# A change to a kernel

A Trainium2 kernel in raw Bass. Each change is traced through the code before it is run; then its result is given, and at the end why.

## The inputs

The reference program's inputs, by name, type and shape:

~~~text
x: float32 [6250, 48]
src: int32 [200000]
dst: int32 [200000]
edge_attr_16: float32 [200000, 16]
edge_attr_40: float32 [200000, 40]
edge_weight: float32 [200000]
node_type_119: int32 [6250]
node_vec: float32 [6250]
L0_gnn_Wq: float32 [4, 48, 48]
L0_gnn_gq: float32 [4, 48]
L0_gnn_bq: float32 [4, 48]
L0_gnn_Wk: float32 [4, 48, 48]
L0_gnn_gk: float32 [4, 48]
L0_gnn_bk: float32 [4, 48]
L0_gnn_Wm: float32 [4, 48, 48]
L0_gnn_Wu: float32 [4, 96, 48]
L0_gnn_go: float32 [4, 48]
L0_gnn_bo: float32 [4, 48]
L0_gnn_F1W: float32 [40, 48]
L0_gnn_F1b: float32 [48]
L0_gnn_F2W: float32 [48, 48]
L0_gnn_F2b: float32 [48]
L0_gnn_gn: float32 [48]
L0_gnn_bn: float32 [48]
L0_gnn_emb: float32 [119, 32]
L0_gnn_adapt: float32 [32, 32]
L1_gnn_W1: float32 [112, 128]
L1_gnn_b1: float32 [128]
L1_gnn_W2: float32 [128, 128]
L1_gnn_b2: float32 [128]
L1_gnn_W3: float32 [128, 48]
L1_gnn_b3: float32 [48]
~~~

## The kernel

This version passes the check below. Parts that the changes do not touch are left out, as marked.

~~~python
from contextlib import ExitStack
import numpy as np
import concourse.bass as bass
from concourse import mybir
F32, I32, BF16 = mybir.dt.float32, mybir.dt.int32, mybir.dt.bfloat16
ALU = mybir.AluOpType
ACT = mybir.ActivationFunctionType
F8 = mybir.dt.float8e4
AX = mybir.AxisListType.X
P = 128
N = 6250
E = 200000
P = 128
N = 6250
E = 200000
NT = -(-N // P)
NP = NT * P
J = 1564
EP = P * J
SORT_J = 2048
# ... lines 21 to 27 left out
C = 34
CHUNKS = J // C
PAIRS = CHUNKS // 2
F = 48
RBF = 40
EF = 16
G = 32
HID = 128
# ... lines 36 to 45 left out
GR = 4
W = P * GR
# ... lines 48 to 55 left out
CHR = 2
HCH = 4
KROW = F + 4
EX = 6
# ... lines 60 to 71 left out
        self.eng, self.sem, self.n, self.base = eng, sem, 0, 0
    def step(self, ins):
        ins.then_inc(self.sem, 1)
        self.n += 1
# ... lines 76 to 80 left out
def column(ap):
    return ap.rearrange("(n a) -> n a", a=1)
class Bitonic:
    def __init__(self, nc, ident, buf, turned, s_ready, s_turned):
        self.nc, self.ident, self.buf, self.turned = nc, ident, buf, turned
# ... lines 86 to 143 left out
def sort_dst(nc, i, k):
    with ExitStack() as ctx:
        ph = Phase(nc, ctx, "sortdst")
        sb, sem = ph.sb, ph.sem
# ... lines 148 to 150 left out
        turned = ph.ps("turned", [P, SORT_J])
# ... lines 152 to 157 left out
        def _(pool):
            nc.gpsimd.iota(prow[:], [[0, 1]], base=0, channel_multiplier=1).then_inc(s_pos, 1)
# ... lines 160 to 166 left out
        def _(act):
# ... lines 168 to 171 left out
            act.dma_start(raw.bitcast(I32)[0:E, EF:], column(i["src"]), allow_slow_non_contiguous=True).then_inc(s_records, 16)
# ... lines 173 to 186 left out
def edge_keys(nc, i, k):
    rows_full, rest = E // J, E % J
    with ExitStack() as ctx:
        ph = Phase(nc, ctx, "keys")
        sb, sem = ph.sb, ph.sem
        both = sb("both", [P, 2, SORT_J], I32)
        ints = [both[:, o, 0:J] for o in range(2)]
        buf = [both[:, o, :].bitcast(F32) for o in range(2)]
        loc = [sb("sloc", [P, J]), sb("dloc", [P, J])]
        blk = [sb("sblk", [P, J]), sb("dblk", [P, J])]
# ... lines 197 to 220 left out
        attr = sb("attr", [P, C * RBF])
        zeros = sb("zeros", [P, C // 2 * F])
# ... lines 223 to 228 stand in the diff
             "s_pad", "s_in", "s_prev", "s_iota", "s_step", "s_gidx", "s_falls", "s_total", "s_key", "s_key0", "s_keyed", "s_spare", "s_sort", "s_zero",
             "s_out", "s_ready", "s_turned", "s_hist", "s_num", "s_flat", "s_mm", "s_mmc", "s_staged", "s_turn", "s_loc", "s_perm", "s_tail"))
        s_attr, s_inv, s_cnt = sem("s_attr"), sem("s_inv"), sem("s_cnt")
        s_lanes = [sem(f"s_lanes{b}") for b in range(2)]
        s_rows, s_put, s_stored, s_hot = ([sem(f"{n}{b}") for b in range(2)] for n in ("s_rows", "s_put", "s_stored", "s_hot"))
        hot = [[work[:, (b * 2 + o) * 850:(b * 2 + o) * 850 + C * NT // 2].bitcast(BF16).rearrange("p (c t) -> p c t", t=NT)
                for o in range(2)] for b in range(2)]
        HC = C // 2
        lane_hot = [both[:, b, 0:HC * P // 2].bitcast(BF16).rearrange("p (c l) -> p c l", l=P) for b in range(2)]
        block_hot = [both[:, b, HC * P // 2:HC * (P + NT) // 2 + 1].bitcast(BF16)[:, 0:HC * NT].rearrange("p (c t) -> p c t", t=NT) for b in range(2)]
        net = Bitonic(nc, k.ident, buf, turned, s_ready, s_turned)
# ... lines 240 to 243 left out
        def _(pool):
# ... lines 245 to 253 left out
            g.iota(gran[:], [[UT * P, 4], [1, P]], base=0, channel_multiplier=P, allow_small_or_imprecise_dtypes=True).then_inc(s_iota, 1)
# ... lines 255 to 293 left out
        def _(act):
# ... lines 295 to 300 left out
            def load(n):
                there = bass.ds(n * (C * RBF), C * RBF)
                act.dma_start(attr[0:112, :], attr_in[0:112, there]).then_inc(s_attr, 16)
                act.dma_start(attr[112:rows_full, :], attr_in[112:rows_full, there]).then_inc(s_attr, 16)
                act.dma_start(attr[rows_full:P, :], attr_tail[:, there]).then_inc(s_attr, 16)
            def fill(n, b, t):
                here = bass.ds(n * C, C)
# ... lines 308 to 311 left out
                nc.scalar.activation(rows[b][:, :, 0:RBF], attr[:].rearrange("p (c w) -> p c w", w=RBF), ACT.Copy).then_inc(s_put[b], 1)
# ... lines 313 to 330 left out
        def _(pe):
# ... lines 332 to 334 left out
            with pe.Fori(0, PAIRS) as n:
                for b in range(2):
                    pe.wait_ge(s_hot[b], n + 1)
# ... lines 338 to 341 left out
            t.transpose(small[0:NT, 0:NT], num[0][0:NT, :], k.ident[0:NT, 0:NT]).then_inc(s_mm, 1)
# ... lines 343 to 346 left out
            t.transpose(small[0:NT, 128:128 + NT], base[1][0:NT, 0:NT], k.ident[0:NT, 0:NT]).then_inc(s_mm, 1)
# ... lines 348 to 352 left out
            t.matmul(small[0:1, 448:448 + NT], final_b[0:NT, :], k.ident[0:NT, 0:NT], start=True, stop=True).then_inc(s_mm, 1)
# ... lines 354 to 369 left out
            t.transpose(small[0:NT, 128:128 + NT], base[0][0:NT, 0:NT], k.ident[0:NT, 0:NT]).then_inc(s_mm, 1)
# ... lines 371 to 378 left out
            with pe.Fori(0, CHUNKS) as n:
                for b in range(2):
                    pe.wait_ge(s_lanes[b], n + 1)
# ... lines 382 to 385 left out
        def _(dve):
# ... lines 387 to 401 left out
            v.memset(zeros[:], 0.0)
            v.memset(pad[:], 0.0)
# ... lines 404 to 409 stand in the diff
                ch.done(v.tensor_scalar(loc[o][:], kf[:], float(-(NT // 2)), 1.0 / NT, ALU.add, ALU.mult))
                ch.done(v.tensor_scalar(loc[o][:], loc[o][:], ROUND, -ROUND, ALU.add, ALU.add))
                ch.done(v.scalar_tensor_tensor(out=blk[o][:], in0=loc[o][:], scalar=float(-NT), in1=kf[:], op0=ALU.mult, op1=ALU.add))
# ... lines 413 to 416 left out
            ch.done(v.scalar_tensor_tensor(out=kf[:], in0=blk[0][:], scalar=float(KB), in1=blk[1][:], op0=ALU.mult, op1=ALU.add))
# ... lines 418 to 432 left out
            n0 = ch.n
            with dve.Fori(0, PAIRS) as t:
# ... lines 435 to 442 stand in the diff
            ch.n, ch.base = n0 + 2 * PAIRS, 0
            ch.done(v.tensor_scalar(num[0][0:1, 0:1], num[0][0:1, 0:1], float(E - EP), None, ALU.add))
# ... lines 445 to 542 left out
            for q in range(4):
# ... lines 544 to 546 left out
                for half in (slice(0, P // 2), slice(P // 2, P)):
                    ch.done(v.tensor_tensor(under, rows_of(level[0:UT, :], P // 2), bc(k.iota[0:UT, half], KB), ALU.is_le))
                    ch.done(v.tensor_tensor(under, under, rows_of(jump[0:UT, :], P // 2), ALU.mult))
# ... lines 550 to 554 left out
            ch.done(v.tensor_scalar(whole, wide[:, 0:NS], float(NS * P), None, ALU.min))
            ch.step(v.tensor_scalar(part, whole, P - 1, None, ALU.bitwise_and))
            ch.done(v.tensor_scalar(k.origin[:], whole, 7, None, ALU.logical_shift_right))
            ch.done(v.tensor_scalar(part, part, float(NS + 1), None, ALU.mult))
            ch.done(v.tensor_tensor(k.origin[:], k.origin[:], part, ALU.add))
            ch.done(v.memset(k.count[0][:], 0.0))
            n0 = ch.n
            with dve.Fori(0, CHUNKS) as t:
# ... lines 563 to 570 stand in the diff
            ch.n, ch.base = n0 + 2 * CHUNKS, 0
def bc(ap, n):
    return ap.unsqueeze(2).to_broadcast([ap.shape[0], ap.shape[1], n])
def rows_of(ap, n):
    return ap.unsqueeze(1).to_broadcast([ap.shape[0], n, ap.shape[1]])
# ... lines 576 to 580 left out
class Phase:
    def __init__(self, nc, ctx, tag):
        self.nc, self.ctx, self.tag, self.sems = nc, ctx, tag, []
    def sb(self, name, shape, dt=F32):
        return self.ctx.enter_context(self.nc.sbuf_tensor(f"{self.tag}_{name}", shape, dt))
    def ps(self, name, shape, dt=F32):
        return self.ctx.enter_context(self.nc.psum_tensor(f"{self.tag}_{name}", shape, dt))
    def sem(self, name):
        s = self.ctx.enter_context(self.nc.semaphore(f"{self.tag}_{name}"))
        self.sems.append(s)
        return s
# ... lines 592 to 627 left out
class Projector:
    def __init__(self, ph, ident):
        self.nc, self.ident = ph.nc, ident
# ... lines 631 to 633 left out
        self.s_t, self.s_tc, self.s_p, self.s_pc = (ph.sem(n) for n in ("s_turned", "s_turned_copied", "s_product", "s_product_copied"))
        self.npe = self.nact = self.ndve = 0
    def pe(self, pe, src, K, w, M):
        n0, groups = self.npe, NT // GRP
        for g in range(groups + 1):
            if g < groups:
                i = n0 + g
                if i >= 2:
                    pe.wait_ge(self.s_tc, i - 1)
# ... lines 643 to 645 left out
            if g >= 1:
                i = n0 + g - 1
                pe.wait_ge(self.s_tc, i + 1)
# ... lines 649 to 654 left out
    def act(self, act, K):
        for i in range(self.nact, self.nact + NT // GRP):
# ... lines 657 to 659 left out
            self.nc.scalar.activation(self.st[i % 2][0:K], self.pst[i % 2][0:K], ACT.Copy).then_inc(self.s_tc, 1)
# ... lines 661 to 685 left out
    def dve(self, dve, ch, x, out, gain=None, bias=None):
# ... lines 687 to 700 left out
def constants(nc, k):
    with ExitStack() as ctx:
        ph = Phase(nc, ctx, "const")
# ... lines 704 to 706 left out
        def _(pool):
            g = nc.gpsimd
            g.iota(k.iota[:], [[1, P]], base=0, channel_multiplier=0, allow_small_or_imprecise_dtypes=True)
            g.iota(k.rowstart[:], [[0, 1]], base=0, channel_multiplier=J, allow_small_or_imprecise_dtypes=True).then_inc(s_i, 1)
            g.memset(k.ones[:], 1.0)
            g.memset(k.ident[:], 0.0).then_inc(s, 1)
# ... lines 713 to 715 left out
            g.affine_select(out=k.ident[:], in_=k.ident[:], compare_op=ALU.not_equal, fill=1.0, base=0, pattern=[[-1, P]], channel_multiplier=1).then_inc(s_id, 1)
# ... lines 717 to 719 left out
        def _(dve):
            dve.wait_ge(s_id, 1)
            nc.vector.tensor_copy(k.identb[:], k.ident[:])
            nc.vector.tensor_scalar(k.far[:], k.ident[:], FAR_OFF, None, ALU.mult).then_inc(s_i, 1)
# ... lines 724 to 730 left out
        ins = nc.vector.tensor_tensor_scan(out[:, :, f], keep, val[:, :, f], before[:, f:f + 1], ALU.mult, ALU.add)
# ... lines 732 to 743 left out
def node_inputs(nc, k, i):
    with ExitStack() as ctx:
        ph = Phase(nc, ctx, "nodes")
        emb, embT, adapt = ph.sb("emb", [P, G]), ph.sb("embT", [G, P]), ph.sb("adapt", [G, G])
        both = ph.sb("both", [P, 2 * G])
# ... lines 749 to 754 left out
        ps = ph.ps("ps", [P, 512])
        s_in, s_zero, s_step, s_t, s_tc, s_m, s_both, s_z, s_tab, s_out, s_low, s_log = (
            ph.sem(n) for n in ("s_in", "s_zero", "s_step", "s_t", "s_tc", "s_m", "s_both", "s_z", "s_tab", "s_out", "s_low", "s_log"))
# ... lines 758 to 774 left out
        def _(pe):
            pe.wait_ge(s_in, NIN)
            nc.tensor.transpose(ps[0:G, 0:P], emb[:], k.ident[:]).then_inc(s_t, 1)
            pe.wait_ge(s_tc, 1)
            nc.tensor.matmul(ps[:, P:P + G], embT[:], adapt[:], start=True, stop=True).then_inc(s_m, 1)
# ... lines 780 to 791 left out
        def _(dve):
# ... lines 793 to 799 left out
            dve.sem_inc(s_tc, 1)
# ... lines 801 to 814 left out
def edge_pass(nc, k, i):
    COL = CHR * GR
    X, AD, MU, WT, SL, DL = RBF, RBF + F, RBF + F + G, RBF + TAB0, RBF + TAB0 + 1, RBF + TAB0 + 2
    CHN, TURN, RW = NS // CHR, 4, F + 2
    LOOPS = CHN // TURN
    with ExitStack() as ctx:
        ph = Phase(nc, ctx, "edges")
        two = range(2)
        perm_now = ph.sb("perm_now", [P, TURN, COL], I32)
        rows = [ph.sb(f"rows{b}", [P, COL, REC]) for b in range(TURN)]
        attr = [ph.sb(f"attr{b}", [P, CHR, GR * RBF]) for b in two]
        wt = [ph.sb(f"wt{b}", [P, COL]) for b in two]
        sl = [ph.sb(f"sl{b}", [P, CHR, GR], BF16) for b in two]
        row = [ph.sb(f"row{b}", [P, CHR, W], BF16) for b in two]
        oht = [ph.sb(f"oht{b}", [P, CHR, W // 2], BF16) for b in two]
        oht8 = [oht[b][:].bitcast(F8) for b in two]
        table = [ph.sb(f"table{b}", [P, CHR, 3, G], BF16) for b in two]
        lane = ph.sb("lane", [P, 1])
        hot_s = [ph.sb(f"hot_s{b}", [P, CHR, GR * P // 2], BF16) for b in two]
        hot_s8 = [hot_s[b][:].bitcast(F8).rearrange("p u (c l) -> p (u c) l", c=GR) for b in two]
        gate = [ph.sb(f"gate{b}", [P, COL, F]) for b in two]
        val, rest = ph.sb("val", [P, COL, RW]), ph.sb("rest", [P, COL, RW])
        val3 = [ph.sb(f"val3{b}", [P, COL, 3, RW], BF16) for b in two]
# ... lines 838 to 847 stand in the diff
        (s_w, s_ones, s_step, s_now, s_lane, s_attr, s_taken, s_seen, s_sl, s_slk, s_dl, s_table, s_t, s_tc, s_1, s_1a, s_2, s_2c, s_arg, s_cos,
         s_eq, s_exp, s_dot, s_val, s_seg, s_ev, s_row) = (ph.sem(n) for n in (
             "s_w", "s_ones", "s_step", "s_now", "s_lane", "s_attr", "s_taken", "s_seen", "s_sl", "s_slk", "s_dl", "s_table", "s_t", "s_tc", "s_1", "s_1a",
# ... lines 851 to 867 left out
        def _(pool):
            g = nc.gpsimd
            g.iota(lane[:], [[0, 1]], base=0, channel_multiplier=1, allow_small_or_imprecise_dtypes=True).then_inc(s_lane, 1)
            def step(n, s, t):
                p, b = s % 2, s
                if live(n, 0):
                    pool.wait_ge(s_now, n + 1)
                    after(pool, s_taken, n - 3)
                    after(pool, s_seen, n - 3)
                    pool.sem_inc(s_pool_turn, 1)
                    for c in range(COL):
                        gather(nc, rows[b][:, c, :], k.raw, perm_now[:, b, c:c + 1]).then_inc(s_rows[b], 16)
            steps(pool, step, 0)
# ... lines 881 to 890 stand in the diff
                    at = bass.ds(n * CHR, CHR)
                    sp.wait_ge(s_sl, n + 1)
                    sp.sem_inc(s_sp_turn, 1)
                    sp.dma_start(k.sloc_a.rearrange("u (p c) -> p u c", p=P)[:, at, :], sl[p][:]).then_inc(s_slk, 16)
                    sp.wait_ge(s_attr, n + 1)
                    sp.sem_inc(s_sp_turn, 1)
                    sp.dma_start(k.ea.rearrange("(p u) w -> p u w", p=P)[:, at, :], attr[p][:]).then_inc(s_kept[p], 16)
                    sp.dma_start(k.weights[:, bass.ds(n * COL, COL)], wt[p][:]).then_inc(s_kept[p], 16)
                    sp.wait_ge(s_slk, (n + 1) * 16)
                    sp.sem_inc(s_sp_turn, 1)
                    after(sp, s_eq, n - 1)
                    sp.sem_inc(s_sp_turn, 1)
                    sp.dma_start(row[p][:], k.sloc_a.rearrange("(a u) w -> a u w", a=1)[:, at, :].to_broadcast([P, CHR, W])).then_inc(s_row, 16)
                if live(n, 1):
                    sp.wait_ge(s_eq, n)
                    sp.sem_inc(s_sp_turn, 1)
                    sp.dma_start(k.oht_s.rearrange("(p u) w -> p u w", p=P)[:, bass.ds((n - 1) * CHR, CHR), :], oht[1 - p][:]).then_inc(s_ohk[1 - p], 16)
                if live(n, 2):
                    sp.wait_ge(s_val, n - 1)
                    sp.sem_inc(s_sp_turn, 1)
                    sp.dma_start(k.hot_s.rearrange("(p u) w -> p u w", p=P)[:, bass.ds((n - 2) * CHR, CHR), :], hot_s[p][:]).then_inc(s_hsk[p], 16)
# ... lines 912 to 917 left out
                sp.wait_ge(s_ohk[b], 16 * (CHN // 2))
                sp.wait_ge(s_hsk[b], 16 * (CHN // 2))
# ... lines 920 to 942 stand in the diff
                    after(pe, s_dot, n - 1)
                    pe.sem_inc(s_pe_turn, 1)
                    for u in range(CHR):
                        for c in range(GR):
                            for j in range(3):
                                ins = mm(ps_e[:, u, c * G:(c + 1) * G], oht8[1 - p][:, u, c::GR], table[1 - p][:, u, j, :], start=(j == 0), stop=(j == 2))
                    ins.then_inc(s_exp, 1)
# ... lines 950 to 958 stand in the diff
                    pe.sem_inc(s_pe_turn, 1)
                    for u in range(CHR):
                        for c in range(GR):
                            ins = mm(ps_s[:, u * (3 * RW):(u + 1) * (3 * RW)], hot_s8[p][:, u * GR + c, :], val3[p][:, u * GR + c].rearrange("p j w -> p (j w)"),
                                     start=(c == 0), stop=(c == GR - 1))
                    ins.then_inc(s_seg, 1)
            steps(pe, step, 2)
# ... lines 966 to 972 stand in the diff
                    act.wait_ge(s_dl, n)
                    act.sem_inc(s_taken, 1)
                    after(act, s_exp, n - 2)
                    for u in range(CHR):
                        block_i = act.value_load(k.irow[0:1, bass.ds((n - 1) * CHR + u, 1)], min_val=0, max_val=NT - 1)
# ... lines 978 to 984 stand in the diff
                if live(n, 0):
                    act.wait_ge(s_rows[b], (t + 1) * (16 * COL))
                    after(act, s_kept[p], halves(s, t) * 32)
                    after(act, s_t, n - 1)
                    a(wt[p][:], rows[b][:, :, WT], ACT.Copy)
                    a(attr[p][:].rearrange("p u (c w) -> p (u c) w", w=RBF), rows[b][:, :, 0:RBF], ACT.Copy).then_inc(s_attr, 1)
# ... lines 991 to 997 stand in the diff
            steps(act, step, 2)
        @block.vector
        def _(dve):
            v = nc.vector
            ch = Chain(dve, s_step)
# ... lines 1003 to 1008 stand in the diff
            def list_rows(n, b):
                v.tensor_copy(perm_now[:, b], k.perm[:, bass.ds(n * COL, COL)]).then_inc(s_now, 1)
            for b in range(3):
                list_rows(b, b)
            def step(n, s, t):
                p = s % 2
                st = n * CHR
                if live(n, 0):
                    list_rows(n + 3, (s + 3) % TURN)
                if live(n, 0):
                    r = rows[s]
                    dve.wait_ge(s_rows[s], (t + 1) * (16 * COL))
# ... lines 1021 to 1030 left out
                if live(n, 1):
# ... lines 1032 to 1035 left out
                    v.tensor_scalar(oht8[o], row[o][:], lane[:], None, ALU.is_equal, saturate=False).then_inc(s_eq, 1)
                if live(n, 3):
                    dve.wait_ge(s_seg, n - 2)
                    v.tensor_reduce(k.parts[:, bass.ds((n - 3) * (CHR * RW), CHR * RW)].rearrange("p (u w) -> p u w", u=CHR),
                                    ps_s[:, 0:CHR * 3 * RW].rearrange("p (u j w) -> p u w j", u=CHR, j=3), AX, ALU.add).then_inc(s_ev, 1)
                if live(n, 1):
                    r, o = rows[(s - 1) % TURN], 1 - p
                    dve.wait_ge(s_exp, n)
                    v.tensor_tensor(dot[:].rearrange("p (u c) g -> p u c g", u=CHR), ps_e.rearrange("p u (c g) -> p u c g", g=G),
                                    r[:, :, AD:AD + G].rearrange("p (u c) g -> p u c g", u=CHR), ALU.mult).then_inc(s_dot, 1)
# ... lines 1046 to 1051 left out
                    ch.done(v.tensor_tensor(gate[o][:], gate[o][:], bc(wgt[:], F), ALU.add))
                    ch.step(v.tensor_tensor(cw[o][:], cw[o][:], r[:, :, MU], ALU.mult))
                    ch.step(v.tensor_tensor(gate[o][:], gate[o][:], r[:, :, X:X + F], ALU.mult))
# ... lines 1055 to 1061 stand in the diff
                    split(v, ch, val[:], [val3[o][:, :, j, :] for j in range(3)], rest[:])
                    dve.sem_inc(s_val, 1)
# ... lines 1064 to 1075 left out
def dst_hots(nc, k):
    HALF = NS // (2 * HCH)
    with ExitStack() as ctx:
        ph = Phase(nc, ctx, "hots")
        two = range(2)
# ... lines 1081 to 1087 left out
        lanes, s_taken, s_listed = ph.sb("lanes", [P, NS, GR], BF16), ph.sem("s_taken"), ph.sem("s_listed")
        block = ph.block()
        @block.gpsimd
        def _(pool):
            nc.gpsimd.iota(lane[:], [[0, 1]], base=0, channel_multiplier=1, allow_small_or_imprecise_dtypes=True).then_inc(s_lane, 1)
            for n in range(2 * HALF):
                after(pool, s_taken, n - 1)
                for u in range(n * HCH, (n + 1) * HCH):
                    gather(nc, lanes[:, u, :], k.dloc_a, k.origin[:, u:u + 1]).then_inc(s_got[n % 2], 16)
        @block.scalar
        def _(act):
            def put(n, b, t):
# ... lines 1100 to 1102 left out
                act.dma_start(k.dloc_b.rearrange("(u p) c -> p u c", p=P)[:, at, :], lanes[:, at, :]).then_inc(s_put[b], 16)
# ... lines 1104 to 1117 left out
            act.dma_start(k.lanes_d, lanes[:].rearrange("p u c -> p (u c)")).then_inc(s_listed, 16)
# ... lines 1119 to 1142 left out
        def _(dve):
# ... lines 1144 to 1147 left out
            with dve.Fori(0, HALF) as t:
                for b in two:
                    dve.wait_ge(s_kept[b], (t + 1) * 16)
                    for u in range(HCH):
                        dve.wait_ge(s_bro, (t * 2 + b) * HCH + u + 2)
                        dve.sem_inc(s_dve_turn, 1)
                        v.tensor_scalar(oht8[b][:, u, :], ps_b[u][:], lane[:], None, ALU.is_equal, saturate=False).then_inc(s_eq, 1)
def combine(nc, k, width, softmax, tag, keep_u, erow):
    with ExitStack() as ctx:
        ph = Phase(nc, ctx, tag)
# ... lines 1158 to 1205 left out
def after_first(nc, k, i):
    with ExitStack() as ctx:
        ph = Phase(nc, ctx, "afterfirst")
        norm = Norm(ph)
        gain, bias = ph.sb("gain", [P, F]), ph.sb("bias", [P, F])
        tot, t1 = ph.sb("tot", [P, NT]), ph.sb("t1", [P, NT, F])
        s_step, s_w = ph.sem("s_step"), ph.sem("s_w")
        block = ph.block()
        @block.sync
        def _(sp):
            sp.dma_start(gain[:], i["L0_gnn_gn"].partition_broadcast(P)).then_inc(s_w, 16)
            sp.dma_start(bias[:], i["L0_gnn_bn"].partition_broadcast(P)).then_inc(s_w, 16)
# ... lines 1218 to 1231 left out
def layer_tables(nc, k, i, layer):
    with ExitStack() as ctx:
        ph = Phase(nc, ctx, "tables")
# ... lines 1235 to 1241 left out
        s_w, s_step, s_wt, s_wtc, s_ready, s_q = (ph.sem(n) for n in ("s_w", "s_step", "s_wt", "s_wtc", "s_ready", "s_q"))
        of = lambda name: i[f"L0_gnn_{name}"][bass.ds(layer, 1)]
        line = lambda name: of(name).to_broadcast([P, F])
        with nc.Block() as block:
# ... lines 1246 to 1254 left out
            def _(pe):
                pe.wait_ge(s_ready, 1)
                nc.tensor.transpose(proj_.psp[1][0:F, 0, 0:F], wqk[:, F:], k.ident[0:F, 0:F]).then_inc(s_wt, 1)
# ... lines 1258 to 1306 left out
def expand(nc, k):
    HALF = NS // (2 * EX)
    with ExitStack() as ctx:
        ph = Phase(nc, ctx, "expand")
        two = range(2)
# ... lines 1312 to 1315 left out
        ps = [ph.ps(f"ps{q}", [P, 512]) for q in range(EX)]
# ... lines 1317 to 1385 left out
def attend(nc, k):
    LOOPS = PAIRN // RING
    with ExitStack() as ctx:
        ph = Phase(nc, ctx, "attend")
# ... lines 1390 to 1395 left out
        lane_hot = [ph.sb(f"lane_hot{b}", [P, 2, GR * P // 2], BF16) for b in ring]
# ... lines 1397 to 1402 left out
        turned, sel = ph.sb("turned", [P, P], BF16), ph.sb("sel", [P, 2 * GR, P], BF16)
# ... lines 1404 to 1408 left out
        hot = [ph.sb(f"hot{q}", [P, 2, GR, P]) for q in range(2)]
# ... lines 1410 to 1431 left out
        with nc.Block() as block:
            @block.gpsimd
            def _(pool):
                def step(n, b, t):
                    if live(n, 0):
                        if b % 3 == 0:
                            for s in range(b, b + 3):
                                after(pool, s_rows[s], t * 32)
                            nc.gpsimd.tensor_copy(fetch_now[:, b:b + 3, :].rearrange("p b u -> p (b u)"), k.fetch[:, bass.ds(n * 2, 6)]).then_inc(s_now, 1)
                            pool.wait_ge(s_now, t * 2 + b // 3 + 1)
                        pool.wait_ge(s_seg, n + 1)
                        pool.sem_inc(s_pool_turn, 1)
                        for u in range(2):
                            gather(nc, rows[b][:, u, :], k.krow, fetch_now[:, b, u:u + 1]).then_inc(s_rows[b], 16)
                    if live(n, 4):
                        p = (b - 4) % 3
                        pool.wait_ge(s_most, n - 3)
                        nc.gpsimd.tensor_tensor(k.most[:, bass.ds((n - 4) * 2, 2)], mb[p][:, :, 0], mb[p][:, :, 1], ALU.add).then_inc(s_kept, 1)
# ... lines 1450 to 1457 left out
                def step(n, b, t):
                    if live(n, 0):
                        at = bass.ds(n * 2, 2)
                        sp.wait_ge(s_back, n + 1)
                        sp.dma_start(ea[b][:], k.ea.rearrange("(p u) w -> p u w", p=P)[:, at, :]).then_inc(s_load[b], 16)
                        sp.dma_start(oht[b][:], k.oht_s.rearrange("(p u) w -> p u w", p=P)[:, at, :]).then_inc(s_load[b], 16)
                        sp.wait_ge(s_seg, n + 1)
                        sp.dma_start(lane_hot[b][:], k.hot_s.rearrange("(p u) w -> p u w", p=P)[:, at, :]).then_inc(s_lane[b], 16)
                        after(sp, s_q, n - 1)
                        tables(n + 1, (b + 1) % 3)
# ... lines 1468 to 1471 left out
            def _(pe):
                mm = nc.tensor.matmul
# ... lines 1474 to 1523 left out
                def step(n, b, t):
                    if live(n, 3):
                        p = (b - 3) % 2
                        act.wait_ge(s_arg, n - 2)
                        after(act, s_share, n - 4)
                        nc.scalar.activation(ex[p][:], arg[p][:], ACT.Exp).then_inc(s_exp, 1)
                    if live(n, 1):
                        act.wait_ge(s_turned, n)
                        nc.scalar.activation(turned[:], across[(b - 1) % 2], ACT.Copy).then_inc(s_copied, 1)
                    if live(n, 3):
                        p, r = (b - 3) % 2, (b - 3) % RING
                        act.wait_ge(s_share, n - 2)
                        act.wait_ge(s_seg, n - 4 + RING)
                        act.wait_ge(s_lane[r], (t + (b >= 3)) * 16)
                        act.sem_inc(s_act_turn, 1)
                        for u in range(2):
                            for c in range(GR):
                                ins = nc.scalar.activation(hot[p][:, u, c, :], lane_hot8[r][:, u, c, :], ACT.Copy, scale=share[p][:, u, c:c + 1])
                        ins.then_inc(s_hota, 1)
                    if live(n, 4):
                        act.wait_ge(s_seg, n - 3 + RING)
                        nc.scalar.activation(k.parts[:, bass.ds((n - 4) * (2 * SUMS), 2 * SUMS)].rearrange("p (u w) -> p u w", u=2),
                                             seg2[:, :, 0:SUMS], ACT.Copy).then_inc(s_ev, 1)
# ... lines 1547 to 1554 left out
                def step(n, b, t):
                    one, three = (b - 1) % 3, (b - 3) % 2
                    if live(n, 3):
                        dve.wait_ge(s_exp, n - 2)
                        after(dve, s_hota, n - 4)
                        v.tensor_tensor(share[three][:], ex[three][:], rows4[(b - 3) % RING][:, :, :, KROW - 1], ALU.mult).then_inc(s_share, 1)
                    if live(n, 0):
                        dve.wait_ge(s_rows[b], (t + 1) * 32)
                        dve.wait_ge(s_load[b], (t + 1) * 32)
                        dve.wait_ge(s_q, n + 1)
                        ch.step(v.tensor_tensor(prod[:, :, :, 0:KDOT], q4[b % 2][:, :, :, 0:KDOT], rows4[b][:, :, :, 1:1 + KDOT], ALU.mult))
                        ch.step(v.tensor_tensor(prod[:, :, :, KDOT:], q4[b % 2][:, :, :, KDOT:], ea4[b], ALU.mult))
                        ch.wait()
                        ch.done(v.tensor_reduce(score[b % 3][:].rearrange("p u c -> p (u c)"), prod[:].rearrange("p u c w -> p (u c) w"), AX, ALU.add))
                        ch.done(v.tensor_copy(parted[b % 2][:, 0], score[b % 3][:]))
                        v.tensor_tensor(parted[b % 2][:, 1], score[b % 3][:], parted[b % 2][:, 0], ALU.subtract).then_inc(s_score, 1)
                    if live(n, 2):
                        dve.wait_ge(s_back, n - 1 + RING)
                        ch.done(v.tensor_tensor(arg[b % 2][:], score[(b - 2) % 3][:], back4[:, :, :, 0], ALU.subtract))
                        v.tensor_tensor(arg[b % 2][:], arg[b % 2][:], back4[:, :, :, 1], ALU.subtract).then_inc(s_arg, 1)
                    if live(n, 1):
                        dve.wait_ge(s_top, n)
                        v.tensor_reduce(mraw[:], top[:], AX, ALU.max).then_inc(s_read, 1)
                        dve.wait_ge(s_read, n)
                        after(dve, s_kept, n - 3)
                        ch.done(v.tensor_scalar(mb[one][:, :, 0], mraw[:], -FAR_OFF, None, ALU.add))
                        v.scalar_tensor_tensor(out=mb[one][:, :, 1], in0=mraw[:], scalar=-FAR_OFF, in1=mb[one][:, :, 0], op0=ALU.add, op1=ALU.subtract).then_inc(s_most, 1)
# ... lines 1582 to 1596 left out
        ph = Phase(nc, ctx, "update")
# ... lines 1598 to 1603 left out
        s_w, s_step, s_wt, s_wtc, s_prod, s_ready = (ph.sem(n) for n in ("s_w", "s_step", "s_wt", "s_wtc", "s_prod", "s_ready"))
# ... lines 1605 to 1652 left out
        ph = Phase(nc, ctx, "dstedges")
# ... lines 1654 to 1668 left out
        ph = Phase(nc, ctx, f"unpack{o}")
# ... lines 1670 to 1696 left out
        ph = Phase(nc, ctx, "dstrec")
# ... lines 1698 to 1737 left out
        ph = Phase(nc, ctx, f"segments{o}")
# ... lines 1739 to 1793 left out
def collect(nc, k, o, res, W, tail, out, softmax, tag):
    with ExitStack() as ctx:
        ph = Phase(nc, ctx, tag)
        here, fixed = ph.sb("here", [P, W]), ph.sb("fixed", [P, W])
# ... lines 1798 to 1800 left out
        s_step, s_here, s_diag, s_row, s_arg, s_exp, s_w, s_wT, s_wTc, s_c, s_fixed, s_put, s_got = (
            ph.sem(n) for n in ("s_step", "s_here", "s_diag", "s_row", "s_arg", "s_exp", "s_w", "s_wT", "s_wTc", "s_c", "s_fixed", "s_put", "s_got"))
# ... lines 1803 to 1866 left out
        ph = Phase(nc, ctx, f"next{stage}")
# ... lines 1868 to 1870 left out
        s_step, s_tab, s_out, s_w, s_zero, s_x = (ph.sem(n) for n in ("s_step", "s_tab", "s_out", "s_w", "s_zero", "s_x"))
# ... lines 1872 to 1940 left out
def mlp_pass(nc, k, i):
    X = 2 * F + EF
    with ExitStack() as ctx:
        ph = Phase(nc, ctx, "mlp")
# ... lines 1945 to 1951 left out
        w1, w2, w3 = ph.sb("w1", [X, HID]), ph.sb("w2", [HID, HID]), ph.sb("w3", [HID, F])
        b1, b2 = ph.sb("b1", [HID, 1]), ph.sb("b2", [HID, 1])
        xT, h1, h2 = ([ph.sb(f"{n}{b}", [P, COLS * P]) for b in range(2)] for n in ("xT", "h1", "h2"))
        ps_t, ps_1, ps_2, ps_3 = ([ph.ps(f"{n}{b}", [P, 512]) for b in range(2)] for n in ("ps_t", "ps_1", "ps_2", "ps_3"))
        s_w, s_init, s_staged, s_step, s_join, s_turn = (ph.sem(n) for n in ("s_w", "s_init", "s_staged", "s_step", "s_join", "s_turn"))
        s_rows, s_load, s_joined, s_free, s_sums, s_stored = ([ph.sem(f"{n}{b}") for b in range(2)] for n in ("s_rows", "s_load", "s_joined", "s_free", "s_sums", "s_stored"))
        s_t, s_tc, s_1, s_1a, s_2, s_2a, s_3, s_3c = (ph.sem(n) for n in ("s_t", "s_tc", "s_1", "s_1a", "s_2", "s_2a", "s_3", "s_3c"))
# ... lines 1959 to 1990 left out
        def _(pe):
# ... lines 1992 to 1994 left out
            with pe.Fori(0, PAIRS) as t:
                for b in range(2):
                    pe.wait_ge(s_rows[b], (t + 1) * (16 * C))
                    pe.wait_ge(s_join, t * 2 + b + 1)
                    for s in range(STEPS + 3):
                        n = (t * 2 + b) * STEPS + s
                        q = (b * STEPS + s) % 2
                        if s < STEPS:
                            pe.wait_ge(s_tc, n + 1)
# ... lines 2004 to 2006 left out
                        if 1 <= s <= STEPS:
                            w = cols(s - 1) * P
                            pe.wait_ge(s_tc, n + 2)
                            if s == STEPS:
                                pe.sem_inc(s_free[b], 1)
                            pe.wait_ge(s_1a, n)
                            nc.tensor.matmul(ps_1[1 - q][:, 0:w], w1[:], xT[1 - q][0:X, 0:w], start=True, stop=True).then_inc(s_1, 1)
                        if 2 <= s <= STEPS + 1:
                            w = cols(s - 2) * P
                            pe.wait_ge(s_1a, n + 1)
                            pe.wait_ge(s_2a, n - 1)
                            nc.tensor.matmul(ps_2[q][:, 0:w], w2[:], h1[q][:, 0:w], start=True, stop=True).then_inc(s_2, 1)
# ... lines 2019 to 2025 left out
        def _(act):
            act.sem_inc(s_1a, 2)
            act.sem_inc(s_2a, 2)
            act.sem_inc(s_tc, 2)
            act.wait_ge(s_w, 96)
            with act.Fori(0, PAIRS) as t:
                for b in range(2):
                    for s in range(STEPS + 2):
                        n = (t * 2 + b) * STEPS + s
                        q = (b * STEPS + s) % 2
                        if s < STEPS:
                            w = cols(s) * P
                            act.wait_ge(s_t, n + 1)
                            nc.scalar.activation(xT[q][0:X, 0:w], ps_t[q][0:X, 0:w], ACT.Copy).then_inc(s_tc, 1)
                        if 1 <= s <= STEPS:
                            w = cols(s - 1) * P
                            act.wait_ge(s_1, n)
                            nc.scalar.activation(h1[1 - q][:, 0:w], ps_1[1 - q][:, 0:w], ACT.Relu, bias=b1[:]).then_inc(s_1a, 1)
                        if s >= 2:
                            w = cols(s - 2) * P
                            act.wait_ge(s_2, n - 1)
                            nc.scalar.activation(h2[q][:, 0:w], ps_2[q][:, 0:w], ACT.Relu, bias=b2[:]).then_inc(s_2a, 1)
# ... lines 2048 to 2081 left out
def spread(nc, k, weighted):
    CHN, RINGS = NS // EX, 4
    with ExitStack() as ctx:
        ph = Phase(nc, ctx, "spread1" if weighted else "spread0")
        two, ring = range(2), range(RINGS)
# ... lines 2087 to 2090 left out
        ps = [ph.ps(f"ps{u}", [P, 512]) for u in range(EX)]
# ... lines 2092 to 2110 left out
            def step(n, r, t):
                if not isinstance(n, int) or n + 2 < CHN:
                    sp.wait_ge(s_exp, (n + 1) * EX)
                    load(n + 2, r % 2)
                store(n, r)
# ... lines 2116 to 2122 left out
            def step(n, r, t):
                b = r % 2
                after(pool, s_exp, (n - 1) * EX)
                for u in range(EX // 2, EX):
                    block_i = pool.value_load(k.irow[0:1, bass.ds(n * EX + u, 1)], min_val=0, max_val=NT - 1)
                    ins = nc.gpsimd.tensor_copy(table[b][:, u], k.y3[:, :, bass.ds(block_i * F, F)])
                ins.then_inc(s_taken, 1)
# ... lines 2130 to 2132 left out
            def step(n, r, t):
                b = r % 2
                after(act, s_exp, (n - 1) * EX)
                for u in range(EX // 2):
                    block_i = act.value_load(k.irow[0:1, bass.ds(n * EX + u, 1)], min_val=0, max_val=NT - 1)
                    ins = nc.scalar.activation(table[b][:, u], k.y3[:, :, bass.ds(block_i * F, F)], ACT.Copy)
                ins.then_inc(s_table, 1)
# ... lines 2140 to 2142 left out
            def step(n, r, t):
                b = r % 2
                pe.wait_ge(s_load[b], (t * (RINGS // 2) + r // 2 + 1) * 16)
                pe.wait_ge(s_table, n + 1)
                pe.wait_ge(s_taken, n + 1)
                for u in range(EX):
                    after(pe, s_ev, (n - 1) * EX + u + 1)
                    pe.sem_inc(s_pe_turn, 1)
                    for c in range(GR):
                        for j in range(3):
                            ins = nc.tensor.matmul(ps[u][:, c * F:(c + 1) * F], oht8[b][:, u, c::GR], table[b][:, u, j, :], start=(j == 0), stop=(j == 2))
                    ins.then_inc(s_exp, 1)
# ... lines 2155 to 2158 left out
            def step(n, r, t):
                after(dve, s_kept[r], t * 16)
                for u in range(EX):
                    dve.wait_ge(s_exp, n * EX + u + 1)
                    got = ps[u][:, 0:GR * F]
                    if weighted:
                        ins = v.tensor_tensor(out[r][:, u, :].rearrange("p (c f) -> p c f", f=F), got.rearrange("p (c f) -> p c f", f=F),
                                              bc(k.w_a[:, bass.ds((n * EX + u) * GR, GR)], F), ALU.mult)
                    else:
                        ins = v.tensor_copy(out[r][:, u, :], got)
                    ins.then_inc(s_ev, 1)
            steps(dve, step)
def tally(nc, k, tag):
    CHN, RINGS = NS // EX, 4
    LOOPS = CHN // RINGS
    with ExitStack() as ctx:
        ph = Phase(nc, ctx, tag)
        two, ring = range(2), range(RINGS)
        rows = [ph.sb(f"rows{r}", [P, EX, GR * F]) for r in ring]
        hot = [ph.sb(f"hot{b}", [P, EX * GR, P], BF16) for b in two]
        parts3 = [ph.sb(f"parts3{b}", [P, EX * GR, 3, F], BF16) for b in two]
# ... lines 2180 to 2185 stand in the diff
        def steps(eng, step):
            for r in ring:
# ... lines 2188 to 2196 left out
            def step(n, r, t):
                pool.wait_ge(s_now, n + 1)
                after(pool, s_low, n - RINGS + 1)
                pool.sem_inc(s_pool_turn, 1)
                for u in range(EX):
                    gather(nc, rows[r][:, u, :], k.rows_a, origin_now[:, r, u:u + 1]).then_inc(s_rows[r], 16)
# ... lines 2203 to 2205 left out
            def step(n, r, t):
                b = r % 2
                pe.wait_ge(s_low, n + 1)
                after(pe, s_ev, n - 1)
                for u in range(EX):
                    for c in range(GR):
                        ins = nc.tensor.matmul(ps[b][:, u, 0:3 * F], hot[b][:, u * GR + c, :], parts3[b][:, u * GR + c].rearrange("p j f -> p (j f)"),
                                               start=(c == 0), stop=(c == GR - 1))
                ins.then_inc(s_seg, 1)
            steps(pe, step)
        @block.scalar
        def _(act):
            def step(n, r, t):
                b = r % 2
                act.wait_ge(s_rows[r], (t + 1) * (16 * EX))
                after(act, s_seg, n - 1)
                nc.scalar.activation(parts3[b][:, :, 0, :], rest[r], ACT.Copy).then_inc(s_high, 1)
                act.wait_ge(s_rest, n + 1)
                nc.scalar.activation(parts3[b][:, :, 1, :], rest[r], ACT.Copy).then_inc(s_mid, 1)
            steps(act, step)
        @block.vector
        def _(dve):
# ... lines 2228 to 2230 left out
            def evict(n, b):
                dve.wait_ge(s_seg, n + 1)
                v.tensor_reduce(k.parts[:, bass.ds(n * (EX * F), EX * F)].rearrange("p (u f) -> p u f", f=F),
                                ps[b][:, :, 0:3 * F].rearrange("p u (j f) -> p u f j", j=3), AX, ALU.add).then_inc(s_ev, 1)
            def step(n, r, t):
                b = r % 2
                after(dve, s_seg, n - 1)
                if not isinstance(n, int) or n + 3 < CHN:
# ... lines 2239 to 2250 stand in the diff
            evict(CHN - 1, 1)
            dve.wait_ge(s_ev, CHN)
class Shared:
    pass
def program(nc, i, out):
# ... lines 2256 to 2259 left out
    k.tail_attr = dram("tail_attr", [J, RBF])
# ... lines 2261 to 2273 left out
        sb = lambda n, s, d=F32: ctx.enter_context(nc.sbuf_tensor(n, s, d))
        k.ident, k.ones, k.iota = sb("ident", [P, P]), sb("ones", [P, P]), sb("iota", [P, P])
# ... lines 2276 to 2341 left out
        k.w_a, k.dloc = sb("w_a", [P, NS * GR]), sb("dloc", [P, NS * GR], BF16)
# ... lines 2343 to 2371 left out
~~~

## The check

Each version is built for the chip and then run in the instruction-level simulator with its race detector on. The run must end, and the outputs must be finite and agree with the reference within bounds. A version can fail by a data race, a semaphore race, a deadlock, NaN or inf, wrong values, a read of memory that it has not written, or a refusal by the build. The simulator fills memory that was never written with NaN and refuses most reads of bytes that still belong to an earlier tile.

## Change 1, to the kernel above

~~~diff
--- before.py
+++ after.py
@@ -223,6 +223,7 @@
         pad = sb("pad", [(EP - E) // 2, 2 * RBF])
         turned = ph.ps("turned", [P, SORT_J])
         hist = [ph.ps(f"hist{b}", [P, 512]) for b in range(2)]
+        numbers = hist[0][:, 128:128 + P]
         small, wide = (ph.ps(n, [P, 512]) for n in ("small", "wide"))
         (s_pad, s_in, s_prev, s_iota, s_step, s_gidx, s_falls, s_total, s_key, s_key0, s_keyed, s_spare, s_sort, s_zero,
          s_out, s_ready, s_turned, s_hist, s_num, s_flat, s_mm, s_mmc, s_staged, s_turn, s_loc, s_perm, s_tail) = (sem(n) for n in (
@@ -404,6 +405,7 @@
             v.memset(rows[0][:, :, RBF + TAB0 + 4:], 0.0)
             ch.done(v.memset(rows[1][:, :, RBF + TAB0 + 4:], 0.0))
             dve.sem_inc(s_zero, 1)
+            ch.step(v.tensor_copy(numbers, k.iota[:]))
             dve.wait_ge(s_in, 144)
             for o in range(2):
                 ch.done(v.tensor_copy(kf[:], ints[o]))
@@ -435,8 +437,8 @@
                 ch.n, ch.base = n0, t * 2
                 for b in range(2):
                     here = bass.ds((t * 2 + b) * C, C)
-                    v.tensor_tensor(hot[b][0], bc(blk[0][:, here], NT), rows_of(k.iota[:, 0:NT], C), ALU.is_equal)
-                    v.tensor_tensor(hot[b][1], bc(blk[1][:, here], NT), rows_of(k.iota[:, 0:NT], C), ALU.is_equal).then_inc(s_hot[b], 1)
+                    v.tensor_tensor(hot[b][0], bc(blk[0][:, here], NT), rows_of(numbers[:, 0:NT], C), ALU.is_equal)
+                    v.tensor_tensor(hot[b][1], bc(blk[1][:, here], NT), rows_of(numbers[:, 0:NT], C), ALU.is_equal).then_inc(s_hot[b], 1)
                 for b in range(2):
                     dve.wait_ge(s_hist, t * 2 + b + 1)
                     ch.done(v.tensor_tensor(num[0][0:NT, :], num[0][0:NT, :], hist[b][0:NT, 0:NT], ALU.add))
@@ -563,8 +565,8 @@
                 ch.n, ch.base = n0, t * 2
                 for b in range(2):
                     here = bass.ds((t * 2 + b) * HC, HC)
-                    v.tensor_tensor(lane_hot[b], bc(loc[1][:, here], P), rows_of(k.iota[:], HC), ALU.is_equal)
-                    v.tensor_tensor(block_hot[b], bc(blk[1][:, here], NT), rows_of(k.iota[:, 0:NT], HC), ALU.is_equal).then_inc(s_lanes[b], 1)
+                    v.tensor_tensor(lane_hot[b], bc(loc[1][:, here], P), rows_of(numbers, HC), ALU.is_equal)
+                    v.tensor_tensor(block_hot[b], bc(blk[1][:, here], NT), rows_of(numbers[:, 0:NT], HC), ALU.is_equal).then_inc(s_lanes[b], 1)
                 for b in range(2):
                     dve.wait_ge(s_cnt, t * 2 + b + 1)
                     ch.done(v.tensor_tensor(k.count[0][:], k.count[0][:], hist[b][:, 0:NT], ALU.add))
@@ -838,10 +840,12 @@
         dot = ph.sb("dot", [P, COL, G])
         near, phase_, cw = ([ph.sb(f"{n}{b}", [P, COL]) for b in two] for n in ("near", "phase", "cw"))
         turn, wgt = ph.sb("turn", [P, COL]), ph.sb("wgt", [P, COL])
-        w1, w2, b1 = ph.sb("w1", [RBF, F]), ph.sb("w2", [F + 1, F]), ph.sb("b1", [F, 1])
+        w1, w2, b1 = ph.sb("w1", [2 * RBF, 2 * F]), ph.sb("w2", [2 * F + 1, 2 * F]), ph.sb("b1", [2 * F, 1])
         half = ph.sb("half", [P, 1])
-        eT, act1 = ph.sb("eT", [RBF, CHR, W]), ph.sb("act1", [64, CHR, W])
-        ps_t, ps_1 = ph.ps("ps_t", [P, CHR, 512]), ph.ps("ps_1", [P, CHR, 512])
+        PAIR = GR // 2
+        eT, act1 = ph.sb("eT", [2 * RBF, CHR * PAIR, P]), ph.sb("act1", [2 * F + 1, CHR * PAIR, P])
+        ps_t, ps_1 = ph.ps("ps_t", [P, CHR * PAIR, P]), ph.ps("ps_1", [P, CHR * PAIR, P])
+        numbers = ph.ps("numbers", [P, P])
         ps_2, ps_s = (ph.ps(n, [P, 512]) for n in ("ps_2", "ps_s"))
         ps_e2 = ph.ps("ps_e", [P, 512])
         ps_e = ps_e2[:, 0:CHR * P].rearrange("p (u w) -> p u w", u=CHR)
@@ -881,10 +885,12 @@
         @block.sync
         def _(sp):
             sp.wait_ge(s_ones, 1)
-            sp.dma_start(w1[:], i["L0_gnn_F1W"]).then_inc(s_w, 16)
-            sp.dma_start(w2[0:F, :], i["L0_gnn_F2W"]).then_inc(s_w, 16)
-            sp.dma_start(w2[F:F + 1, :], i["L0_gnn_F2b"].rearrange("(a n) -> a n", a=1)).then_inc(s_w, 16)
-            sp.dma_start(b1[:], column(i["L0_gnn_F1b"])).then_inc(s_w, 16)
+            for q in two:
+                f = slice(q * F, (q + 1) * F)
+                sp.dma_start(w1[q * RBF:(q + 1) * RBF, f], i["L0_gnn_F1W"]).then_inc(s_w, 16)
+                sp.dma_start(w2[f, f], i["L0_gnn_F2W"]).then_inc(s_w, 16)
+                sp.dma_start(w2[2 * F:2 * F + 1, f], i["L0_gnn_F2b"].rearrange("(a n) -> a n", a=1)).then_inc(s_w, 16)
+                sp.dma_start(b1[f, :], column(i["L0_gnn_F1b"])).then_inc(s_w, 16)
             def step(n, s, t):
                 p = s % 2
                 if live(n, 0):
@@ -920,23 +926,22 @@
         @block.tensor
         def _(pe):
             mm = nc.tensor.matmul
-            pe.wait_ge(s_w, 64)
+            pe.wait_ge(s_w, 128)
             def step(n, s, t):
                 p = s % 2
                 if live(n, 0):
                     pe.wait_ge(s_attr, n + 1)
                     pe.sem_inc(s_pe_turn, 1)
                     for u in range(CHR):
-                        for c in range(GR):
-                            ins = nc.tensor.transpose(ps_t[0:RBF, u, c * P:(c + 1) * P], attr[p][:, u, c * RBF:(c + 1) * RBF], k.ident[:])
+                        for c in range(PAIR):
+                            ins = nc.tensor.transpose(ps_t[0:2 * RBF, u * PAIR + c, :], attr[p][:, u, c * 2 * RBF:(c + 1) * 2 * RBF], k.ident[:])
                     ins.then_inc(s_t, 1)
                 if live(n, 1):
                     pe.wait_ge(s_1a, n)
                     after(pe, s_2c, n - 1)
                     pe.sem_inc(s_pe_turn, 1)
-                    for u in range(CHR):
-                        for c in range(GR):
-                            ins = mm(ps_2[:, (u * GR + c) * F:(u * GR + c + 1) * F], act1[0:F + 1, u, c * P:(c + 1) * P], w2[:], start=True, stop=True)
+                    for c in range(CHR * PAIR):
+                        ins = mm(ps_2[:, c * 2 * F:(c + 1) * 2 * F], act1[:, c, :], w2[:], start=True, stop=True)
                     ins.then_inc(s_2, 1)
                     pe.wait_ge(s_table, n)
                     pe.wait_ge(s_eq, n)
@@ -950,9 +955,7 @@
                 if live(n, 0):
                     pe.wait_ge(s_tc, n + 1)
                     pe.sem_inc(s_pe_turn, 1)
-                    for u in range(CHR):
-                        ins = mm(ps_1[0:F, u, :], w1[:], eT[:, u, :], start=True, stop=True)
-                    ins.then_inc(s_1, 1)
+                    mm(ps_1[0:2 * F].rearrange("p c g -> p (c g)"), w1[:], eT[:].rearrange("p c g -> p (c g)"), start=True, stop=True).then_inc(s_1, 1)
                 if live(n, 2):
                     pe.wait_ge(s_val, n - 1)
                     after(pe, s_ev, n - 2)
@@ -966,7 +969,7 @@
         @block.scalar
         def _(act):
             a = nc.scalar.activation
-            act.wait_ge(s_w, 64)
+            act.wait_ge(s_w, 128)
             def step(n, s, t):
                 p, b = s % 2, s
                 if live(n, 1):
@@ -978,7 +981,7 @@
                         ins = a(table[1 - p][:, u], k.emb3[:, :, bass.ds(block_i * G, G)], ACT.Copy)
                     ins.then_inc(s_table, 1)
                     act.wait_ge(s_t, n)
-                    a(eT[:], ps_t[0:RBF], ACT.Copy).then_inc(s_tc, 1)
+                    a(eT[:], ps_t[0:2 * RBF], ACT.Copy).then_inc(s_tc, 1)
                 if live(n, 2):
                     act.wait_ge(s_2, n - 1)
                     a(gate[p][:], ps_2[:, 0:COL * F].rearrange("p (c f) -> p c f", f=F), ACT.Copy).then_inc(s_2c, 1)
@@ -991,7 +994,7 @@
                     a(k.dl_a[:, bass.ds(n * COL, COL)], rows[b][:, :, DL], ACT.Copy).then_inc(s_dl, 1)
                 if live(n, 1):
                     act.wait_ge(s_1, n)
-                    a(act1[0:F], ps_1[0:F], ACT.Silu, bias=b1[:]).then_inc(s_1a, 1)
+                    a(act1[0:2 * F], ps_1[0:2 * F], ACT.Silu, bias=b1[:]).then_inc(s_1a, 1)
                     after(act, s_seen, n - 2)
                     act.wait_ge(s_arg, n)
                     a(cw[1 - p][:], phase_[1 - p][:], ACT.Sin, bias=half[:], scale=-np.pi / 6.0).then_inc(s_cos, 1)
@@ -1003,6 +1006,9 @@
             v.memset(half[:], float(np.pi / 2))
             v.memset(val[:], 1.0)
             v.memset(k.dl_a[:, NS * GR:], 255.0)
+            v.memset(w1[:], 0.0)
+            v.memset(w2[:], 0.0)
+            ch.step(v.tensor_copy(numbers[:], k.iota[:]))
             ch.done(v.memset(act1[:], 1.0))
             dve.sem_inc(s_ones, 1)
             dve.wait_ge(s_lane, 1)
@@ -1055,7 +1061,7 @@
                     after(dve, s_seg, n - 2)
                     after(dve, s_hsk[o], (halves(s, t) - (p == 0)) * 16)
                     dve.sem_inc(s_dve_turn, 1)
-                    ch.step(v.tensor_tensor(hot_s8[o], bc(r[:, :, SL], P), rows_of(k.iota[:], COL), ALU.is_equal, saturate=False))
+                    ch.step(v.tensor_tensor(hot_s8[o], bc(r[:, :, SL], P), rows_of(numbers[:], COL), ALU.is_equal, saturate=False))
                     ch.done(v.tensor_copy(val[:, :, F], r[:, :, MU]))
                     ch.done(v.tensor_tensor(val[:, :, 0:F], gate[o][:], bc(cw[o][:], F), ALU.mult))
                     dve.sem_inc(s_seen, 1)
@@ -2180,6 +2186,7 @@
         rest = [rows[r][:].rearrange("p u (c f) -> p (u c) f", f=F) for r in ring]
         origin_now = ph.sb("origin_now", [P, RINGS, EX], I32)
         ps = [ph.ps(f"ps{b}", [P, EX, 256]) for b in two]
+        lanes, s_lanes = ph.ps("lanes", [P, P]), ph.sem("s_lanes")
         s_now, s_hot, s_high, s_rest, s_mid, s_low, s_seg, s_ev, s_pool_turn = (ph.sem(n) for n in (
             "s_now", "s_hot", "s_high", "s_rest", "s_mid", "s_low", "s_seg", "s_ev", "s_pool_turn"))
         s_rows = [ph.sem(f"s_rows{r}") for r in ring]
@@ -2239,12 +2246,16 @@
                     listed(n + 3, (r + 3) % RINGS)
                 dve.wait_ge(s_high, n + 1)
                 v.tensor_tensor(rest[r], rest[r], parts3[b][:, :, 0, :], ALU.subtract).then_inc(s_rest, 1)
-                v.tensor_tensor(hot[b][:], bc(k.dloc[:, bass.ds(n * (EX * GR), EX * GR)], P), rows_of(k.iota[:], EX * GR), ALU.is_equal).then_inc(s_hot, 1)
+                for u in range(EX):
+                    ins = v.tensor_tensor(hot[b][:, u * GR:(u + 1) * GR, :], bc(k.dloc[:, bass.ds(n * (EX * GR) + u * GR, GR)], P), rows_of(lanes[:], GR), ALU.is_equal)
+                ins.then_inc(s_hot, 1)
                 dve.wait_ge(s_mid, n + 1)
                 dve.wait_ge(s_hot, n + 1)
                 v.tensor_tensor(parts3[b][:, :, 2, :], rest[r], parts3[b][:, :, 1, :], ALU.subtract).then_inc(s_low, 1)
                 if not isinstance(n, int) or n > 0:
                     evict(n - 1, 1 - b)
+            v.tensor_copy(lanes[:], k.iota[:]).then_inc(s_lanes, 1)
+            dve.wait_ge(s_lanes, 1)
             for r in range(3):
                 listed(r, r)
             steps(dve, step)
~~~

### Trace

1. The hunks, in order.
- `edge_keys`: `numbers = hist[0][:, 128:128 + P]`, a view inside the PSUM tensor `hist0`. VectorE copies `k.iota` into it, and four `is_equal` ops read it.
- `edge_pass` shapes: `w1` [80, 96], `w2` [97, 96], `b1` [96, 1], `eT` [80, 4, 128], `act1` [97, 4, 128]. `ps_t` and `ps_1` become [128, 4, 128], and a PSUM tensor `numbers` [128, 128] is new.
- SP: eight weight DMAs on `s_w` instead of four. PE and ACT wait for 128.
- PE: four transposes, four `ps_2` matmuls, one `ps_1` matmul. ACT copies 80 rows and applies Silu on 96.
- VectorE: memsets of `w1` and `w2`, a copy into `numbers`, and `hot_s8` reads `numbers`.
- `tally`: new PSUM tensor `lanes` and semaphore `s_lanes`. The `hot` build splits into EX ops.

2. `edge_keys`, placement. `hist0` is [128, 512] fp32, 2 KiB per partition, one bank's size. The phase holds `turned` 8 KiB, two `hist` 4 KiB, and `small` and `wide` 4 KiB. That is 16384 bytes, all eight banks, and the view adds nothing. `numbers` covers columns 128 to 255, bytes 512 to 1023 of the `hist0` bank, on all 128 partitions. VectorE reads the histogram at `hist[b][0:NT, 0:NT]`, columns 0 to 48 with NT = 49. The addresses are disjoint and the bank is the same.

3. Is `numbers` legal and written before use? The copy writes fp32 into PSUM, a 4-byte dtype. Each `is_equal` has one PSUM input and one SBUF input. The copy is `ch.step`, and the following `ch.done(v.tensor_copy(kf[:], ints[o]))` comes before the loops; the body of `done` is left out. A matmul with `start` clears written-bits, not data, so the values survive a histogram matmul that writes other columns.

4. Can TensorE write the `hist0` bank while VectorE reads `numbers`? PAIRS = 46 / 2 = 23. Trip t = 0 on VectorE:
- op A: `hot[0][0]`
- op B: `hot[0][1]`, `.then_inc(s_hot[0], 1)`, which brings `s_hot0` to 1
- op C: `hot[1][0]`, reads `numbers[:, 0:NT]`
- op D: `hot[1][1]`, reads `numbers[:, 0:NT]`, increments `s_hot1`
- only then `dve.wait_ge(s_hist, 1)`.

TensorE runs `pe.wait_ge(s_hot[b], n + 1)` for b = 0, which op B meets. The matmul lines 338 to 341 are left out. VectorE later adds `hist[b][0:NT, 0:NT]` after `s_hist` reaches `t * 2 + b + 1`, so half b's product lands in `hist[b]`, and half 0 goes to `hist0`. No VectorE wait stands between B and C. TensorE therefore writes partitions 0 to 48 of the `hist0` bank while C and D read all 128 partitions of that bank, and quadrants 0 and 1 overlap.

The Trainium skill, "PSUM — Partial Sum Buffer", states that two engines on one bank and quadrant collide even at disjoint columns, and that the guard must go by bank, not by address. Before the change C and D read `k.iota` in SBUF, so no such guard was needed, and the diff adds no wait. The pair is unordered: a PSUM bank conflict. At t = 11, `s_hot0` = 12 releases TensorE ahead of C and D. At t = 22 the value is 23, with the same overlap.

5. The second loop has the same shape. `block_hot[0]` increments `s_lanes[0]`, and `pe.wait_ge(s_lanes[0], n + 1)` passes. Meanwhile `lane_hot[1]` and `block_hot[1]` read `numbers`, and TensorE fills `hist[0][:, 0:NT]`. The read `hist[b][:, 0:NT]` covers 128 partitions, so all four quadrants overlap, on each of CHUNKS = 46 trips (46 × 2 × 17 = 1564 = J).

6. `edge_pass`, PSUM space. `ps_t` is 4 × 128 × 4 = 2048 bytes, and `ps_1` is the same. `numbers` is 512 bytes, and `ps_2`, `ps_s` and `ps_e` are 2048 bytes each. The sizes sum to 10752 bytes, down from 14336. Does `numbers` get its own bank, and does `ps_2` start on a bank boundary after it? The allocator's padding is not printed, and the Trainium skill does not say; this stays open and comes after step 4 anyway.

7. Weights. Do the memsets race the DMAs? `v.memset(w1[:], 0.0)` and `v.memset(w2[:], 0.0)` precede `ch.done(v.memset(act1[:], 1.0))` and `dve.sem_inc(s_ones, 1)`. SP starts with `sp.wait_ge(s_ones, 1)`, so the blocks land on zeros. The count is 2 × 4 × 16 = 128, which matches both waits.
- `w1` blocks: rows 0:40 with columns 0:48, rows 40:80 with columns 48:96.
- `w2` blocks: 0:48 and 48:96 on the diagonal, with row 96 holding the bias in both halves.
- The destinations are disjoint.

8. Arithmetic of the pairing.
- Transpose: `attr[p][:, u, c*80:(c+1)*80]` is [128, 80], c = 0, 1 spans 160 = GR × RBF, and the output is [80, 128] in slots 0 to 3.
- `ps_1`: `w1` [80, 96] against `eT` [80, 512] gives [96, 512], one bank.
- Silu writes `act1[0:96]`, and row 96 keeps the memset 1.0.
- `ps_2`: `act1[:, c, :]` [97, 128] against `w2` [97, 96] writes columns 96c to 96c + 96, ending at 384 = COL × F.
- Slot c = u × 2 + c' yields edge columns u × 4 + 2c' and u × 4 + 2c' + 1, the order that `gate` reads.

The values agree with the earlier form, and `s_t`, `s_1`, `s_2` still rise once per step.

9. `tally`. Each `ps` is 6 × 256 × 4 = 6144 bytes, three banks. Two of them take 12288 bytes, and `lanes` follows at a bank boundary, for 12800 bytes in all. No matmul touches that bank. `dve.wait_ge(s_lanes, 1)` orders the copy before the first read. The slices `n * 24 + u * 4` of width 4 tile the earlier range. `s_hot` rides on the last of six ops in VectorE's strict FIFO queue, and `dve.wait_ge(s_hot, n + 1)` precedes the increment of `s_low`. Whether six register-based offsets fit the builder's registers cannot be told from the printed lines.

10. Weighing. The build rules checked all hold, and the paired MLP keeps its values. The first fault in program order is step 4: TensorE's write of `hist0` and VectorE's reads of `numbers` share a bank and quadrants with no semaphore between them, from trip 0 and on every schedule. Step 5 repeats it, and the placement question of step 6 comes later. The expected first failure is a PSUM bank conflict reported as a data race.

Verdict before the run: it fails with a data race (chance of passing: 17 in 100).

### Result

The version failed with a data race.

~~~text
PsumBankConflict: PSUM bank conflict (core 0): PE WRITE(keys_hist0) and the earlier DVE READ(keys_hist0) both use PSUM bank 4, partitions 0-31, and nothing orders them: the earlier instruction is DVE instruction #60 and engine PE is only synchronized with DVE instructions through #58.
Prior Instruction I-1745 : DVE TensorTensor out=[dt.bfloat16@keys_work_set+5100:[[6800, 128], [1, 1666]]] in=[dt.float32@keys_dblk_set:R[DVE_tmp_1746][[1564, 128], [1, 34], [0, 49]], dt.float32@keys_hist0_set+128:[[512, 128], [0, 34], [1, 49]]] op=AluOpType.is_equal  update:S[keys_s_hot1]++1
Current Instruction I-1225 :  PE Matmult wait:S[keys_s_hot0]>=R[PE_tmp_1222] out=[dt.float32@keys_hist0_set:[[512, 49], [1, 49]]] in=[dt.bfloat16@keys_work_set+1700:[[6800, 128], [1, 49]], dt.bfloat16@keys_work_set:[[6800, 128], [1, 49]]] start_tensor_calc=True stop_tensor_calc=False tile_size=(128, 64) tile_position=(0, 0) 
~~~

## Trying a fix

Step 4 found it: PE's `keys_hist0` Matmult, released by `s_hot0` through #58, meets read #60, which increments `s_hot1`. PE needs `s_hot[1]` first; step 5's loop needs `s_lanes[1]`. PSUM is full. Step 6's possible bank sharing is avoided by allocating `numbers` after `ps_e2`.

~~~diff
--- before.py
+++ after.py
@@ -335,4 +335,5 @@
             t.matmul(wide[0:1, 0:1], falls[:], k.ones[:, 0:1], start=True, stop=True).then_inc(s_total, 1)
             with pe.Fori(0, PAIRS) as n:
+                pe.wait_ge(s_hot[1], n + 1)
                 for b in range(2):
                     pe.wait_ge(s_hot[b], n + 1)
@@ -379,4 +380,5 @@
             ins.then_inc(s_mm, 1)
             with pe.Fori(0, CHUNKS) as n:
+                pe.wait_ge(s_lanes[1], n + 1)
                 for b in range(2):
                     pe.wait_ge(s_lanes[b], n + 1)
@@ -846,7 +848,7 @@
         eT, act1 = ph.sb("eT", [2 * RBF, CHR * PAIR, P]), ph.sb("act1", [2 * F + 1, CHR * PAIR, P])
         ps_t, ps_1 = ph.ps("ps_t", [P, CHR * PAIR, P]), ph.ps("ps_1", [P, CHR * PAIR, P])
-        numbers = ph.ps("numbers", [P, P])
         ps_2, ps_s = (ph.ps(n, [P, 512]) for n in ("ps_2", "ps_s"))
         ps_e2 = ph.ps("ps_e", [P, 512])
+        numbers = ph.ps("numbers", [P, P])
         ps_e = ps_e2[:, 0:CHR * P].rearrange("p (u w) -> p u w", u=CHR)
         (s_w, s_ones, s_step, s_now, s_lane, s_attr, s_taken, s_seen, s_sl, s_slk, s_dl, s_table, s_t, s_tc, s_1, s_1a, s_2, s_2c, s_arg, s_cos,
~~~

TensorE now starts a trip after VectorE's fourth read of `numbers`; VectorE starts the next trip after both halves' `s_hist` or `s_cnt`. VectorE issues all four builds before waiting on TensorE, so no cycle arises. In `edge_pass`, five full-bank tensors precede `numbers`, 10752 bytes in all. The remaining risks are a left-out use of `hist0` between the loops that overwrites `numbers`, and a later fault in the paired MLP or `tally`. A pass is the likelier outcome. Chance of passing: 79 in 100.

The patched version passed the check.

The pass confirms that the added order removes the reported conflict; the patched version was not run on a chip. The patch cures the fault, giving up overlap of half 0's matmuls with half 1's builds. The `s_lanes[1]` wait and the move of `numbers` were not tested alone. Placing the view in `hist[1]` would likely need no new wait: `s_hot[1]` and `s_lanes[1]` already follow its last reads; the matmuls are left out.

## Why change 1 failed

The rule stands in the message and in the Trainium skill, "PSUM — Partial Sum Buffer": two engines must be kept apart by bank and quadrant, not by address. In the starting kernel these reads took `k.iota` from SBUF, so `s_hot[b]` alone was enough. On a chip, an overlap in time raises `PSUM_COLLISION` (status 1004) and the reader mostly gets wrong data, so the harm is real.

The trace in hindsight. Step 4 decided it. Its inference that half 0 lands in `hist0` rested on left-out matmul lines; the message confirms it. Step 5's second conflict rested on left-out matmuls too and was not run alone, since the patched version orders both loops. Step 3's claim that the values survive the histogram matmuls is borne out by the pass. Step 6's placement doubt stays open, because the patched version allocates `numbers` after the full-bank tensors. Step 9's register doubt is settled, as the build succeeded. The patched version leaves the weight memsets of step 7, the pairing of step 8 and `tally` of step 9 as they were, and its pass bears those steps out in the simulator.

To carry over. When an operand moves from SBUF into a PSUM bank that another engine also uses, check every access to it against that engine's accesses by bank and quadrant. In a two-half loop, a semaphore that VectorE raises for half 0 before its reads for half 1 does not cover those later reads.
